# Re-spacing the previous chunk's scatters and finishes during the last MoE chunk, with the matching PSUM bank rotation of the second expert matmul

A Trainium2 kernel in raw Bass, reviewed for correctness before it was run.

## The reference

~~~python
import numpy as np
import jax
import jax.numpy as jnp
def _softmax(x, axis=-1):
    return jax.nn.softmax(x, axis=axis)
def _gelu(x):
    return jax.nn.gelu(x, approximate=True)
def _silu(x):
    return jax.nn.silu(x)
def _sigmoid(x):
    return jax.nn.sigmoid(x)
def _layernorm(x, axis=-1, eps=1e-05):
    m = jnp.mean(x, axis=axis, keepdims=True)
    v = jnp.var(x, axis=axis, keepdims=True)
    return (x - m) / jnp.sqrt(v + eps)
def _scatter_add(tgt, idx, src, axis=0):
    return tgt.at[idx].add(src)
def _segment_sum(src, seg, n):
    return jax.ops.segment_sum(src, seg, n)
kernel_name = 'mk_adj_ffn_d1_adj_r2_1f863c'
def setup_inputs(seed: int=0):
    np.random.seed(seed)
    _w = jnp.asarray
    def _rec_inputs():
        import jax
        import jax.numpy as jnp
        _gk = jax.random.key(seed)
        x = -0.0002928 + 1 * jax.random.normal(jax.random.fold_in(_gk, 1), (32, 256, 256), jnp.float32)
        _a = jax.random.bernoulli(jax.random.fold_in(_gk, 2), 0.0625, (256, 256))
        adj = _a.astype(jnp.int32)
        return (x, adj)
    x, adj = _rec_inputs()
    def _L0_gnn_setup():
        import jax, jax.numpy as jnp
        import numpy as np
        D_MODEL = 256
        NUM_HEADS = 8
        D_HEAD = D_MODEL // NUM_HEADS
        B, N = (4, 1024)
        key = jax.random.key(seed)
        ks = jax.random.split(key, 10)
        s = 1.0 / np.sqrt(D_MODEL)
        inp = {'h': jax.random.normal(ks[0], (B, N, D_MODEL), dtype=jnp.float32), 'adj': jax.random.randint(ks[1], (N, N), 0, 2, dtype=jnp.int32), 'Wq': jax.random.uniform(ks[2], (D_MODEL, D_MODEL), jnp.float32, -s, s), 'bq': jax.random.uniform(ks[3], (D_MODEL,), jnp.float32, -s, s), 'Wk': jax.random.uniform(ks[4], (D_MODEL, D_MODEL), jnp.float32, -s, s), 'bk': jax.random.uniform(ks[5], (D_MODEL,), jnp.float32, -s, s), 'Wv': jax.random.uniform(ks[6], (D_MODEL, D_MODEL), jnp.float32, -s, s), 'bv': jax.random.uniform(ks[7], (D_MODEL,), jnp.float32, -s, s), 'Wo': jax.random.uniform(ks[8], (D_MODEL, D_MODEL), jnp.float32, -s, s), 'bo': jax.random.uniform(ks[9], (D_MODEL,), jnp.float32, -s, s)}
        return inp
    _L0_gnn_all = _L0_gnn_setup()
    _L0_gnn_in = {k: v for k, v in _L0_gnn_all.items() if k in ('Wq', 'bq', 'Wk', 'bk', 'Wv', 'bv', 'Wo', 'bo')}
    del _L0_gnn_all
    def _L0_ffn_setup():
        import jax, jax.numpy as jnp
        import numpy as np
        NEXPERTS = 16
        key = jax.random.key(seed)
        k1, k2, k3, k4 = jax.random.split(key, 4)
        B, S, D = (4, 1024, 256)
        E, Sets, F = (16, 4, 32)
        scale = 0.02
        return {'x': jax.random.normal(k1, (B, S, D), dtype=jnp.float32), 'controller': jax.random.normal(k2, (D, E, Sets), dtype=jnp.float32) * scale, 'f1': jax.random.normal(k3, (D, E, Sets, F), dtype=jnp.float32) * scale, 'f2': jax.random.normal(k4, (E, Sets, F, D), dtype=jnp.float32) * scale}
    _L0_ffn_all = _L0_ffn_setup()
    _L0_ffn_in = {k: v for k, v in _L0_ffn_all.items() if k in ('controller', 'f1', 'f2')}
    del _L0_ffn_all
    return {'x': x, 'adj': adj, 'L0_gnn_Wq': _L0_gnn_in['Wq'], 'L0_gnn_bq': _L0_gnn_in['bq'], 'L0_gnn_Wk': _L0_gnn_in['Wk'], 'L0_gnn_bk': _L0_gnn_in['bk'], 'L0_gnn_Wv': _L0_gnn_in['Wv'], 'L0_gnn_bv': _L0_gnn_in['bv'], 'L0_gnn_Wo': _L0_gnn_in['Wo'], 'L0_gnn_bo': _L0_gnn_in['bo'], 'L0_ffn_controller': _L0_ffn_in['controller'], 'L0_ffn_f1': _L0_ffn_in['f1'], 'L0_ffn_f2': _L0_ffn_in['f2']}
def reference(x, adj, L0_gnn_Wq, L0_gnn_bq, L0_gnn_Wk, L0_gnn_bk, L0_gnn_Wv, L0_gnn_bv, L0_gnn_Wo, L0_gnn_bo, L0_ffn_controller, L0_ffn_f1, L0_ffn_f2):
    import jax
    import jax.numpy as jnp
    def _L0_gnn_ref(h, adj, Wq, bq, Wk, bk, Wv, bv, Wo, bo):
        import jax, jax.numpy as jnp
        import numpy as np
        D_MODEL = 256
        NUM_HEADS = 8
        D_HEAD = D_MODEL // NUM_HEADS
        B, N = (4, 1024)
        b, n, _ = h.shape
        def split_heads(x):
            return x.reshape(b, n, NUM_HEADS, D_HEAD).transpose(0, 2, 1, 3)
        q = split_heads(h @ Wq.T + bq)
        k = split_heads(h @ Wk.T + bk)
        v = split_heads(h @ Wv.T + bv)
        scale = 1.0 / np.sqrt(D_HEAD)
        scores = jnp.einsum('bhqd,bhkd->bhqk', q, k) * scale
        mask = (adj == 0)[None, None, :, :]
        scores = jnp.where(mask, -jnp.inf, scores)
        attn = jax.nn.softmax(scores, axis=-1)
        out = jnp.einsum('bhqk,bhkd->bhqd', attn, v)
        out = out.transpose(0, 2, 1, 3).reshape(b, n, D_MODEL)
        return out @ Wo.T + bo
    def _L0_ffn_ref(x, controller, f1, f2):
        import jax, jax.numpy as jnp
        import numpy as np
        NEXPERTS = 16
        B, S, D = x.shape
        t = NEXPERTS
        grouped = x.reshape(B, S // t, t, D)
        cont_logits = jnp.einsum('bgtd,des->bgtes', grouped, controller)
        tie = jnp.linspace(0.0, 1e-06, t, dtype=x.dtype).reshape(t, 1, 1)
        cont_logits = cont_logits + tie
        cont_perm = (cont_logits == jnp.max(cont_logits, axis=-3, keepdims=True)).astype(x.dtype)
        intermediate = jnp.einsum('bgtd,desf->bgtesf', grouped, f1)
        inner = jnp.einsum('bgtesf,bgtes->bgesf', intermediate, cont_perm)
        inner = jax.nn.relu(inner)
        inter2 = jnp.einsum('bgesf,esfd->bgesd', inner, f2)
        result = jnp.einsum('bgesd,bgtes->bgtd', inter2, cont_perm)
        return result.reshape(B, S, D)
    x = x + _L0_gnn_ref(_layernorm(x, axis=-1), adj, L0_gnn_Wq, L0_gnn_bq, L0_gnn_Wk, L0_gnn_bk, L0_gnn_Wv, L0_gnn_bv, L0_gnn_Wo, L0_gnn_bo)
    x = x + _L0_ffn_ref(_layernorm(x, axis=-1), L0_ffn_controller, L0_ffn_f1, L0_ffn_f2)
    return x
_drawn_inputs = setup_inputs
def setup_inputs(seed=0):
    import zlib
    import numpy as np
    out = dict(_drawn_inputs(seed))
    spreads = {}
    factors = {'L0_gnn_bq': 28.886, 'L0_gnn_bk': 64.0, 'L0_gnn_bv': 2.804}
    for name, (base, spread) in spreads.items():
        noise = np.random.default_rng([zlib.crc32(name.encode()), seed]).standard_normal(out[name].shape)
        drawn = base * np.exp(spread * noise) if base else spread * noise
        out[name] = jnp.asarray(drawn.astype(out[name].dtype))
    for name, factor in factors.items():
        out[name] = (out[name] * factor).astype(out[name].dtype)
    return out
~~~

## The kernel before

This version passed the check below.

Parts that the change does not touch are left out, as marked.

~~~python
from contextlib import ExitStack
import numpy as np
import concourse.bass as bass
from concourse import mybir
F32 = mybir.dt.float32
F32R = mybir.dt.float32r
BF16 = mybir.dt.bfloat16
I32 = mybir.dt.int32
ALU = mybir.AluOpType
ACT = mybir.ActivationFunctionType
AX = mybir.AxisListType
P = 128
HEADS = 8
EPS = 1e-5
MASKED = 3.0e38
HIGHEST = 3.4e38
T = 16
def gnn_moe_kernel(nc, x, adj, Wq, bq, Wk, bk, Wv, bv, Wo, bo, controller, f1, f2, out):
    B, N, D = x.shape
    DH = D // HEADS
    KT = D // P
    QT = N // P
    G = HEADS * DH // P
    HPG = P // DH
    PAIRS = HEADS // 2
    SCALE = float(1.0 / np.sqrt(DH))
    TILES = B * N // P
    ES = controller.shape[1] * controller.shape[2]
    F = f1.shape[3]
    CT = 16
    CHUNKS = TILES // CT
    UT = 4
    UNITS = CT // UT
    GPT = P // T
    CG = CT * GPT
    CP = CG // 2
    QUADS = ES // 4
    TWOS = QUADS // 2
    SLOTS = 5
    QUARTERS = P // 32
    NORMS = 4
    REGIONS = 7
    AHEAD = 2
    RELUS = 4
    assert D == 2 * P and N == 2 * P and DH == 32 and ES == 64 and F == 32 and CG == P and B % 4 == 0
    HALF = ES // 2
    scratch = nc.dram_tensor("scratch", (2, CHUNKS * CG, HALF * D), F32, kind="Internal").ap()
# ... lines 48 to 57 left out
    with ExitStack() as ctx:
        def sb(name, shape, dt=F32):
            return ctx.enter_context(nc.sbuf_tensor(name, shape, dt))
        def sem(name):
            return ctx.enter_context(nc.semaphore(name))
# ... lines 63 to 88 left out
        def place(name, shape, dt=F32):
            v = nc.alloc_sbuf_tensor_at(name, shape, dt, offset=at[0])
            at[0] += int(np.prod(shape[1:])) * (2 if dt == BF16 else 4)
            return v
        parts = place("parts", [P, 2, 4, G, N], F32R)
# ... lines 94 to 96 left out
        WT = place("WT", [P, 4, KT, D])
# ... lines 98 to 103 left out
        OT = place("OT", [P, G, N])
# ... lines 105 to 112 left out
        XS = place("XS", [P, KT, ES, CG])
        stage = place("stage", [P, SLOTS, 4, D])
        h2, permT = [None] * NORMS, [None] * REGIONS
        h2[3] = place("h2_3", [P, UT, D])
        for r in (6, 2, 5, 4, 3):
# ... lines 118 to 126 left out
        LT = place("LT", [P, UT * P // 2])
        XT = XS[:, :, :, :].rearrange("p k r (b g) -> p (k r b g)", g=4)\
            .rearrange("p (k b two r g) -> p k b two r g", k=KT, two=2, r=ES, g=4)
        XR = stage
        assert max(at[0], attention_end) <= nc.sbuf_usable_end
        banks = ctx.enter_context(nc.psum_tensor("bank", [P, 8, 512], F32))
        bank = [banks[:, i, :] for i in range(8)]
        S = bank[0:3]
        PTb = bank[4:6]
        Ob = bank[6]
        M = (bank[7], bank[3])
# ... lines 138 to 191 left out
        def in_loop(n):
            return not isinstance(n, int)
        def batches(eng, body):
            body(0, 0, False)
# ... lines 196 to 201 left out
        def xbatch(v, b):
            return v[:, b * QT:b * QT + QT, :] if isinstance(b, int) else v[:, bass.ds(b * QT, QT), :]
        def xtile(i):
            return X1[:, i, :] if isinstance(i, int) else X1[:, bass.ds(i, 1), :].rearrange("p o d -> p (o d)")
        def prev(b):
            return b - 1
# ... lines 208 to 215 left out
        def stack_landed(b, par, j):
            if isinstance(b, int) and b == 0 and j == 2:
                return first_stack, 64
            apart = 64 if par == 0 and j == 2 else 0
            return stacked[par][j], (64 * (b // 2 + 1) if isinstance(b, int) else (b - par) * 32 + 64) - apart
        def s_bank(n):
            return S[n % 3]
        def selected(c, k, r):
            return XS[:, k, r, :] if c < CHUNKS - 1 else XT[:, k, :, :, r, :]
        LOWS, HIGHS = UT - 1, UT + 1
        def lows(n, t):
# ... lines 227 to 230 left out
            return (4, 6, 0)[(2 * t + hf) % 3]
        def copy_selected(copy, c, tile, hf):
            b = pair_of(tile % UT, hf)
            if c == CHUNKS - 1:
                return copy(XT[:, :, tile, :, :, 2 * hf:2 * hf + 2],
                            banks[:, b:b + 2, 0:2 * P].rearrange("p j (k two e) -> p k two e j", k=KT, two=2))
            first = GPT * tile + 4 * hf
            return copy(XS[:, :, :, first:first + 4].rearrange("p k e (j two) -> p k e j two", two=2),
                        banks[:, b:b + 2, 0:2 * P].rearrange("p j (k two e) -> p k e j two", k=KT, two=2))
        def weight_bank(w):
            return bank[(0, 1, 2, 6)[w]]
        def out_bank(s):
            return bank[6 + s % 2]
        def turned_products(q, hf):
            b = second_bank(CHUNKS - 1, q // 2, hf)
            first = row_of(4 * q + 2 * hf)
            return XT[:, :, :, :, first:first + 3:2, :].rearrange("p k b two r g -> p r (k b) two g"), \
                banks[:, b:b + 2, q % 2 * D:q % 2 * D + D].rearrange("p j (s two g) -> p j s two g", two=2, g=4)
        def turned_columns(i, j, k):
            return XT[:, k, i, :, :, j].rearrange("p two r -> p (two r)")
        def turned_bank(i, hf):
            return bank[2 * (i % 3) + hf]
        def save_turned(copy, i, hf):
            return copy(stage[:, i % SLOTS, 2 * hf:2 * hf + 2, :].rearrange("p j d -> p (j d)"), turned_bank(i, hf)[:, :])
        def scatters(u):
            return ((), (0, 1), (2, 3), (4, 5))[u]
        LATE = (6, 7)
        ROUNDS = ((0, (0, 1)), (5, (2, 3)), (9, (4, 5)), (13, (6, 7)))
        def region(n):
            return n % REGIONS
        def chosen(tile, j):
            return permT[region(tile // UT)][:, (tile % UT * 4 + j) * 32:(tile % UT * 4 + j) * 32 + 32]
        def second_bank(c, w, hf):
            if c < CHUNKS - 1 or w < len(LATE):
                return 4 + 2 * hf
            return (2, 4, 6)[(2 * (w - len(LATE)) + hf) % 3]
        def products(c, q, hf):
            b = 4 + 2 * hf
            return stage[:, quad_slot(c, q), 2 * hf:2 * hf + 2, :], banks[:, b:b + 2, q % 2 * D:q % 2 * D + D]
        def stack_rows(par, j, r):
            chosen = (slice(0, 3, 2), slice(0, 4, 3), slice(1, 3, 1), slice(1, 4, 2))[r]
            src = parts[32 * j:32 * j + 32, par, :, :, :].rearrange("p s g n -> p s (g n)")
            return stack[32 * r:32 * r + 32, par, j, :, :].bitcast(F32), src[:, chosen, :].bitcast(F32)
        def spread_quarter(a):
            return rbc[:, a, :], turned[32 * a:32 * a + 32, 0, :].unsqueeze(1).broadcast_to([32, 4, P])
        def quad_turn(c, q):
            return c * (QUADS + CT) + q
        def tile_turn(c, tile):
            return c * (QUADS + CT) + QUADS + tile
        def quad_slot(c, q):
            return quad_turn(c, q) % SLOTS
        def tile_slot(c, tile):
            return tile_turn(c, tile) % SLOTS
        def turns_of(turn, tiles):
            return sum(1 for t in range(turn % SLOTS, turn + 1, SLOTS) if (t % (QUADS + CT) >= QUADS) == tiles)
        def arrived(c, tile):
            return turns_of(tile_turn(c, tile), True) * 32
        def landed(c, q):
            return turns_of(quad_turn(c, q), False) * 16
        def tiles_read(c, tile):
            return c * CT + tile + 1
        @block.sync
        def _(sp):
            def load_x(b, par):
                if in_loop(b) or (b - par) * 8 > 0:
                    sp.wait_ge(x_in[par], (b - par) * 8)
                sp.dma_start(xbatch(X1, b), xbatch(xt, b)).then_inc(x_in[par], 16)
            def stack_parts(b, par):
                sp.wait_ge(q_saved, b + 1)
                sp.wait_ge(k_saved, b + 1)
                for j in range(HPG):
                    for r in range(4):
                        if not (isinstance(b, int) and b == 0 and (j == 0 and r > 1 or j == 2)):
                            sp.dma_start(*stack_rows(par, j, r)).then_inc(stacked[par][j], 16)
            def spread_rows(b, quarters=range(QUARTERS)):
# ... lines 306 to 335 left out
            def gather(c, tile, half):
                if tile >= SLOTS and half == 0:
                    sp.wait_ge(sc_ready, tiles_read(c, tile - SLOTS))
                slot = tile_slot(c, tile)
# ... lines 340 to 347 left out
            EARLY = 4
# ... lines 349 to 367 left out
        def _(pool):
# ... lines 369 to 385 left out
            def spread_reciprocals(b):
                pool.wait_ge(rsum_done, b + 1)
                if in_loop(b) or b > 0:
                    pool.wait_ge(turn_done, b)
                every = [P, G * QT * HPG, 32 // HPG]
# ... lines 391 to 398 left out
            def refine(b):
                X, Y, A, C = (root[:, j, :] for j in range(4))
# ... lines 401 to 427 left out
            def batch(b, par, last):
                if in_loop(b) or b > 0:
                    spread_reciprocals(prev(b))
                if par == 1 and (in_loop(b) or b + 4 < B):
                    refine(b)
                add_bo(b, par, last)
                if isinstance(b, int) and b == B - 2:
                    pool.wait_ge(ctl_in, 16)
                    nc.gpsimd.tensor_copy(ctl[:, :, :].rearrange("p k (e half) -> p k half e", half=2),
# ... lines 437 to 460 left out
        def _(pe):
# ... lines 462 to 512 left out
            def scores(b, par, n):
                pr, t = divmod(n, 2)
                if t == 0:
                    pe.wait_ge(*stack_landed(b, par, pr))
                before = n - 3 if n > 2 else (-2, -1, -3)[n]
                if in_loop(b) or b * 8 + before + 1 > 0:
                    pe.wait_ge(max_done, b * 8 + before + 1)
                for h in range(2):
# ... lines 521 to 525 left out
            def p_transpose(b, h):
                pr = h // 2
                if h % 2 == 0:
                    pe.wait_ge(exp_done, b * 8 + 2 * pr + 2)
                if in_loop(b) or b * 4 + pr > 0:
                    pe.wait_ge((pt_dve, pt_act)[h % 2], b * 4 + pr)
                for k in range(QT):
# ... lines 533 to 536 left out
            def pv(b, par, g, into=Ob):
                pe.wait_ge((pt_dve, pt_act)[g], b * 4 + 4)
                if g == 0:
                    if in_loop(b) or b > 0:
                        pe.wait_ge(onorm_done, b)
                    pe.wait_ge(v_saved, b + 1)
# ... lines 543 to 549 left out
            def o_project(b, last=False):
                pe.wait_ge(onorm_done, b + 1)
                if not last:
                    pe.wait_ge(q_saved, b + 3)
                for t in range(QT):
# ... lines 555 to 597 left out
            def batch(b, par, last):
                first = isinstance(b, int) and b == 0
                late = isinstance(b, int) and b >= B - 2
                if not (first or last):
                    k_project(b + 1)
                scores(b, par, 0)
                if first:
                    pe.wait_ge(bias_done, 1)
                scores(b, par, 1)
                if not first:
                    p_transpose(prev(b), 6)
                    p_transpose(prev(b), 7)
                if last:
                    pe.wait_ge(res_done, b - 1)
                    unit_transpose(0, (M[0], M[1]))
                if not last:
                    q_project(b + 1)
                if not first:
                    pv(prev(b), 1 - par, 0)
                    pv(prev(b), 1 - par, 1)
# ... lines 618 to 622 left out
                if last:
                    pe.wait_ge(ctl_done, 1)
                    logits(0, M[0])
                if not last:
                    v_project(b + 1)
                scores(b, par, 5)
# ... lines 629 to 632 left out
                if last:
                    one_hot_transpose(0, M[0])
                if not late:
                    h_transpose(b + 2)
                if not first:
                    o_project(prev(b), last)
                p_transpose(b, 4)
# ... lines 640 to 650 left out
            def select(n, t):
# ... lines 652 to 654 left out
                if tile == 0:
                    pe.wait_ge(perm_done, AHEAD)
                if t == 0 and n > 0 and n % UNITS == 0:
                    pe.wait_ge(st_dve, n // UNITS * QUADS)
                    pe.wait_ge(st_act, n // UNITS * QUADS)
                for hf in range(2):
                    if t == 0 and n > 0:
                        pe.wait_ge((sel_dve, sel_act)[hf], (lows(n, 0), highs(n, 0))[hf])
                    elif (t, hf) == (1, 0) and n + AHEAD < CHUNKS * UNITS:
                        pe.wait_ge(h2T_saved, n + AHEAD + 1)
                    elif (t, hf) == (1, 0):
                        pe.wait_ge(sel_act, highs(n - 1, 3))
                    elif (t, hf) == (1, 1):
                        pe.wait_ge(sel_dve, lows(n, 0) + 1)
                    elif (t, hf) == (2, 0):
                        pe.wait_ge(sel_act, highs(n, 0) + 1)
                    elif (t, hf) == (2, 1):
                        pe.wait_ge(sel_dve, lows(n, 1) + 1)
                    elif (t, hf) == (3, 0):
                        pe.wait_ge(sel_act, highs(n, 1) + 1)
                    elif (t, hf) == (3, 1):
                        pe.wait_ge(sel_act, highs(n, 2) + 1)
                    for k in range(KT):
                        for j in (2 * hf, 2 * hf + 1):
                            r = slice(32 * j, 32 * j + 32)
                            last = nc.tensor.matmul(bank[pair_of(t, hf) + j % 2][:, k * P:k * P + P], h2[n % NORMS][r, t, k * P:k * P + P],
                                                    permR[r, n % 2, t * P:t * P + P], start=True, stop=True)
                    last.then_inc((sel_low, sel_ready)[hf], 1)
            def expand(c, w):
                if w > 1:
                    pe.wait_ge(in_dve, c * TWOS + w - 1)
                for i in range(2):
                    q = 2 * w + i
                    for k in range(KT):
                        for j in range(4):
                            last = nc.tensor.matmul(bank[w % 2][32 * j:32 * j + 32, i * CG:i * CG + CG],
                                                    f1s[:, k, 4 * q + j, :], selected(c, k, row_of(4 * q + j)),
                                                    start=(k == 0), stop=(k == KT - 1))
                last.then_inc(in_ready, 1)
            def contract(c, w):
                n = c * TWOS + w
                pe.wait_ge(in_dve, n + 1)
                if c == CHUNKS - 1 and w == len(LATE):
                    pe.wait_ge(fin_done, c * (CT // 2))
                    pe.wait_ge(st_act, 2 * n)
                elif c == CHUNKS - 1 and w > len(LATE):
                    pe.wait_ge(st_act, 2 * n)
                    pe.wait_ge(st_dve, 2 * (n - 1))
                elif n > 0:
                    pe.wait_ge(st_act, 2 * n)
                    pe.wait_ge(st_dve, 2 * n)
                for i in range(2):
                    q = 2 * w + i
                    if c == CHUNKS - 1:
                        for k in range(KT):
                            for j in range(4):
                                r = slice(32 * j, 32 * j + 32)
                                last = nc.tensor.matmul(bank[second_bank(c, w, j // 2) + j % 2][:, i * D + k * P:i * D + k * P + P],
                                                        f2s[r, q, k * P:k * P + P], inner[r, 2 * (w % RELUS) + i, :],
                                                        start=True, stop=True)
                    else:
                        for j in range(4):
                            r = slice(32 * j, 32 * j + 32)
                            last = nc.tensor.matmul(bank[4 + j][:, i * D:i * D + D],
                                                    inner[r, 2 * (w % RELUS) + i, :], f2s[r, q, :],
                                                    start=True, stop=True)
                last.then_inc(f2_ready, 1)
            def turn_back(i):
                if i == 0:
                    pe.wait_ge(st_dve, CHUNKS * QUADS)
# ... lines 725 to 734 left out
            def scatter_last(s):
                pe.wait_ge(t_dve, 2 * s + 2)
                pe.wait_ge(t_act, 2 * s + 2)
                if s > 1:
                    pe.wait_ge(fin_done, (CHUNKS - 1) * (CT // 2) + s - 1)
                for tt in range(2):
                    for j in range(4):
                        i = 2 * s + tt
                        last = nc.tensor.matmul(out_bank(s)[32 * j:32 * j + 32, tt * D:tt * D + D],
                                                chosen((CHUNKS - 1) * CT + i, j), stage[:, i % SLOTS, j, :],
                                                start=True, stop=True)
                    last.then_inc(sc_ready, 1)
            def scatter(c, s):
                n = c * (CT // 2) + s
                if n > 0:
                    pe.wait_ge(fin_done, n)
                for tt in range(2):
                    tile = 2 * s + tt
                    pe.wait_ge(gathered[tile_slot(c, tile)], arrived(c, tile))
                    for j in range(4):
                        last = nc.tensor.matmul(bank[3][32 * j:32 * j + 32, tt * D:tt * D + D],
                                                chosen(c * CT + tile, j), XR[:, tile_slot(c, tile), j, :],
                                                start=True, stop=True)
                    last.then_inc(sc_ready, 1)
            def unit(c, u):
                n = c * UNITS + u
                ahead = n + AHEAD < CHUNKS * UNITS
                pairs = scatters(u) if c > 0 else ()
                if ahead:
                    if n > 0:
                        pe.wait_ge(sel_act, highs(n - 1, 3))
                    unit_transpose(n + AHEAD)
                select(n, 0)
                if n + 1 < CHUNKS * UNITS:
                    one_hot_transpose(n + 1)
                if n == 0:
                    o_project(B - 1, True)
                select(n, 1)
                if pairs:
                    scatter(c - 1, pairs[0])
                if ahead:
                    logits(n + AHEAD)
                select(n, 2)
                select(n, 3)
                if pairs:
                    scatter(c - 1, pairs[1])
            def experts(c):
                pe.wait_ge(sel_dve, (c + 1) * UNITS * LOWS)
                pe.wait_ge(sel_act, (c + 1) * UNITS * HIGHS)
                if c == 0:
                    pe.wait_ge(ffn_in, 16 * 2)
                expand(c, 0)
                for w in range(TWOS):
                    if w + 1 < TWOS:
                        expand(c, w + 1)
                    if c > 0 and w < len(LATE):
                        scatter(c - 1, LATE[w])
                    contract(c, w)
            for c in range(CHUNKS):
                for u in range(UNITS):
                    unit(c, u)
                experts(c)
            for first, pairs in ROUNDS:
                for i in range(first, min(first + (4 if first else SLOTS), CT)):
                    turn_back(i)
                for s in pairs:
                    scatter_last(s)
        @block.scalar
        def _(act):
            for w, W in enumerate((Wq, Wk)):
                act.dma_start(wtmp[:, 2 * w:2 * w + 2, :], W.rearrange("(t p) i -> p t i", p=P)).then_inc(w_in[w], 16)
            for t, b in ((bqs, bq), (bks, bk), (bvs, bv)):
                act.dma_start(t[:, :], b.rearrange("(g p) -> p g", p=P), allow_slow_non_contiguous=True).then_inc(b_in, 16)
            for w, W in ((2, Wv), (3, Wo)):
                act.dma_start(wtmp[:, 2 * w:2 * w + 2, :], W.rearrange("(t p) i -> p t i", p=P)).then_inc(w_in[w], 16)
            act.dma_start(bob[:, :, :], bo.partition_broadcast(P).unsqueeze(1).broadcast_to([P, 2, D])).then_inc(bo_in, 16)
            def save_weight(w):
                act.wait_ge(wt_ready, w + 1)
                nc.scalar.mul(WT[:, w, :, :], weight_bank(w)[:, :], -SCALE if w == 0 else 1.0).then_inc(wt_saved, 1)
            def save_h2T(n, ks=(bank[0], bank[1])):
                act.wait_ge(h2T_ready, n + 1)
# ... lines 816 to 824 left out
            def apply_norm(b, par):
                c = QT * par
                act.wait_ge(root_done, b + 1)
                if in_loop(b) or b > 0:
                    act.wait_ge(hT_ready, b)
                for t in range(QT):
# ... lines 831 to 833 left out
            def save_v(b, par):
                act.wait_ge(v_ready, b + 1)
                if in_loop(b) or b > 1:
                    act.wait_ge(pv_ready, 2 * b - 2)
                nc.scalar.copy(Vs[:, par, :, :], M[0][:, :].rearrange("p (t d) -> p t d", t=QT)).then_inc(v_saved, 1)
            def save_high(b, par, which, ready, bias, done):
                act.wait_ge(ready, b + 1)
                if which == 1 or isinstance(b, int) and b == 0:
                    for j in range(HPG):
                        if in_loop(b) or b > 1:
                            act.wait_ge(*stack_landed(b - 2, par, j))
                for g in range(G):
# ... lines 846 to 852 left out
            def exps(b, n):
                pr, t = divmod(n, 2)
                if n == 0:
                    if in_loop(b) or b > 0:
                        act.wait_ge(rsum_done, b)
                act.wait_ge(max_done, b * 8 + n + 1)
# ... lines 859 to 863 left out
            def save_pt(b, h):
                act.wait_ge(pt_ready, b * 8 + h + 1)
                if in_loop(b) or 2 * b + h % 2 - 1 > 0:
                    act.wait_ge(pv_ready, 2 * b + h % 2 - 1)
                nc.scalar.copy(PTs[:, h, :], PTb[h % 2][:, :]).then_inc(pt_act, 1)
# ... lines 869 to 886 left out
            def batch(b, par, last):
                first = isinstance(b, int) and b == 0
                late = isinstance(b, int) and b >= B - 2
                if not last:
                    save_k(b + 1, 1 - par)
                if not first:
                    save_pt(prev(b), 7)
                if not late:
                    apply_norm(b + 2, par)
                exps(b, 0)
                if last:
                    save_h2T(0, (M[0], M[1]))
                if not last:
                    save_q(b + 1, 1 - par)
                exps(b, 1)
                exps(b, 2)
                save_pt(b, 1)
                exps(b, 3)
                if not last:
                    save_v(b + 1, 1 - par)
                exps(b, 4)
                exps(b, 5)
                if not late:
                    save_hT(b + 2)
                save_pt(b, 3)
# ... lines 912 to 962 left out
        def _(dve):
# ... lines 964 to 973 left out
            def root_step(i, variance, buffer):
                X, Y, A, C = (buffer[:, j, :] for j in range(4))
                if i == 0:
                    return nc.vector.tensor_scalar(X, variance, EPS, None, ALU.add)
                if i == 1:
                    return nc.vector.tensor_scalar(Y.bitcast(I32), X.bitcast(I32), -0.5, float(0x5f3759df),
# ... lines 980 to 985 left out
            ROOT_STEPS = 11
# ... lines 987 to 993 left out
            def sums_of(b):
                for half in range(2):
                    dve.wait_ge(x_in[half], (b // 2) * 16 + 16 if isinstance(b, int) else b * 8 + 16)
                mark(nc.vector.memset(newt[:, :], 0.0))
                for t in range(2 * QT):
# ... lines 999 to 1013 left out
            def first_step(i, b):
# ... lines 1015 to 1018 left out
                else:
                    nc.vector.scalar_tensor_tensor(shift[:, own], mv[:, own, 0], -1.0, root[:, 1, own], ALU.mult, ALU.mult)\
                        .then_inc(root_done, 1)
            def step(i, b, guess=None):
                chain_wait()
                if i == 1:
# ... lines 1025 to 1033 left out
            def save_low(b, par, which, g):
# ... lines 1035 to 1039 left out
                if g == G - 1:
                    low.then_inc((q_saved, k_saved)[which], 1)
            def maximum(b, n, between=None):
                pr, t = divmod(n, 2)
                if t == 0:
# ... lines 1045 to 1048 left out
                for h in range(2):
                    last = nc.vector.tensor_tensor_reduce(
                        out=Ps[:, pr % 2, t, h, :], in0=s_bank(n)[:, h * N:h * N + N], in1=masks[:, t, :],
                        scale=1.0, scalar=HIGHEST, op0=ALU.add, op1=ALU.min, accum_out=nmax[:, pr % 2, t, h:h + 1])
                    if h == 0 and between is not None:
                        between()
                last.then_inc(max_done, 1)
            def save_pt(b, h):
                dve.wait_ge(pt_ready, b * 8 + h + 1)
                if in_loop(b) or 2 * b + h % 2 - 1 > 0:
                    dve.wait_ge(pv_ready, 2 * b + h % 2 - 1)
                nc.vector.tensor_copy(PTs[:, h, :], PTb[h % 2][:, :]).then_inc(pt_dve, 1)
            def reciprocals(b, between):
                dve.wait_ge(exp_done, b * 8 + 8)
                if in_loop(b) or b > 0:
                    dve.wait_ge(spread_done, b)
                nc.vector.reciprocal(rsum[:, :, :, :], sums[:, :, :, :]).then_inc(rsum_done, 1)
# ... lines 1066 to 1076 left out
            def residual(b):
# ... lines 1078 to 1080 left out
                nc.vector.tensor_tensor(xb, xb, M[1][:, :].rearrange("p (t d) -> p t d", t=QT), ALU.add)\
                    .then_inc(res_done, 1)
            def sums_of_result(b, between=None):
                dve.wait_ge(res_done, b + 1)
                nc.vector.memset(newt[:, :], 0.0)
                for t in range(QT):
                    last = nc.vector.bn_stats(stats[:, t, :], xtile(b * QT + t))
                    if t == 0 and between is not None:
                        between()
                mark(last)
            def keep_statistics(b):
                chain_wait()
                tiles = slice(b * QT, b * QT + QT) if isinstance(b, int) else bass.ds(b * QT, QT)
                nc.vector.tensor_copy(mv2[:, tiles, :], mvr[:, :, :])
            def tied_logits(n, src=bank[2]):
# ... lines 1096 to 1118 left out
            dve.wait_ge(adj_in, 16)
            link(nc.vector.tensor_scalar(adjf, adjs, 0, None, ALU.not_equal))
            link(nc.vector.tensor_reduce(nanv[:, 0, :], adjf, AX.X, ALU.max))
            link(nc.vector.reciprocal(nanv[:, 1, :], nanv[:, 0, :]))
# ... lines 1123 to 1140 left out
            FRONT = 4
            BACK = 2
            PAIR = FRONT + 2 * BACK
            assert PAIR % 2 == 0
            def batch(b, par, last):
                first = isinstance(b, int) and b == 0
                ahead = par == 1 and (in_loop(b) or b + 4 < B)
                def norm_step(i):
                    if ahead:
                        if i < 2:
                            step(i, b + 3, guess_done)
                    elif isinstance(b, int) and b == B - 3 and i < ROOT_STEPS:
                        roots_step(i, slice(0, (B - 4) * QT), early_root)
                if isinstance(b, int) and b > B - 4:
                    chain[0], chain[1] = chain[0] + chain[1], 0
                else:
                    chain[0], chain[1] = (before if first else
                                          (b - par) * (PAIR // 2) + (before - BACK + par * BACK)), 0
                maximum(b, 0)
                if not first:
                    turn(prev(b))
                    save_pt(prev(b), 6)
# ... lines 1163 to 1166 left out
                maximum(b, 1)
                if not last:
                    save_low(b + 1, 1 - par, 1, 0)
                    save_low(b + 1, 1 - par, 1, 1)
                maximum(b, 2)
                if not last:
                    save_low(b + 1, 1 - par, 0, 0)
                    save_low(b + 1, 1 - par, 0, 1)
# ... lines 1175 to 1183 left out
                if last:
                    one_hot(0)
                if not first:
                    normalise(prev(b))
                norm_step(2)
# ... lines 1189 to 1192 left out
                maximum(b, 7, lambda: norm_step(6))
                if not first:
                    residual(prev(b))
                norm_step(7)
                save_pt(b, 4)
                norm_step(8)
                if not first:
                    sums_of_result(prev(b), lambda: norm_step(9))
                    mean_variance(mvr, QT)
                norm_step(10)
                if not first:
                    keep_statistics(prev(b))
                reciprocals(b, lambda: norm_step(11))
# ... lines 1206 to 1216 left out
                mean_variance(mvr, QT)
                keep_statistics(B - 1)
                mark(nc.vector.memset(newt[:, :], 0.0))
            def save_selected(c, u, t):
                dve.wait_ge(sel_low, c * CT + u * UT + t + 1)
                copy_selected(nc.vector.tensor_copy, c, u * UT + t, 0).then_inc(sel_dve, 1)
            def late_root_steps(c, u, t):
                if c == 0 and 2 <= u * UT + t < ROOT_STEPS + 2:
                    roots_step(u * UT + t - 2, slice((B - 4) * QT, TILES), late_root)
            def finish(c, s):
                n = c * (CT // 2) + s
                dve.wait_ge(sc_ready, 2 * n + 2)
                xb = X1[:, 2 * n:2 * n + 2, :]
                product = out_bank(s) if c == CHUNKS - 1 else bank[3]
                nc.vector.tensor_tensor(xb, xb, product[:, :].rearrange("p (t d) -> p t d", t=2), ALU.add)\
                    .then_inc(fin_done, 1)
            def save_turned_half(i):
                dve.wait_ge(t_ready, i + 1)
                if i >= SLOTS:
                    dve.wait_ge(sc_ready, tiles_read(CHUNKS - 1, i - SLOTS))
                save_turned(nc.vector.tensor_copy, i, 0).then_inc(t_dve, 1)
            def unit(c, u):
                n = c * UNITS + u
                ahead = n + AHEAD < CHUNKS * UNITS
                pairs = scatters(u) if c > 0 else ()
                save_selected(c, u, 0)
                late_root_steps(c, u, 0)
                save_selected(c, u, 1)
                if n == 0:
                    last_result()
                late_root_steps(c, u, 1)
                if pairs:
                    finish(c - 1, pairs[0])
                if ahead:
                    tied_logits(n + AHEAD)
                late_root_steps(c, u, 2)
                if ahead:
                    group_maximum()
                save_selected(c, u, 3)
                late_root_steps(c, u, 3)
                if pairs:
                    finish(c - 1, pairs[1])
                if ahead:
                    one_hot(n + AHEAD)
            def experts(c):
                def save_inner(w):
                    dve.wait_ge(in_ready, c * TWOS + w + 1)
                    if w >= RELUS:
                        dve.wait_ge(f2_ready, c * TWOS + w - RELUS + 1)
                    s = 2 * (w % RELUS)
                    nc.vector.tensor_scalar(inner[:, s:s + 2, :].rearrange("p i g -> p (i g)"), bank[w % 2][:, 0:2 * CG],
                                            0.0, None, ALU.max).then_inc(in_dve, 1)
                save_inner(0)
                save_inner(1)
                for w in range(TWOS):
                    if c > 0 and w < len(LATE):
                        finish(c - 1, LATE[w])
                    dve.wait_ge(f2_ready, c * TWOS + w + 1)
                    for q in (2 * w, 2 * w + 1):
                        if c == CHUNKS - 1:
                            nc.vector.tensor_copy(*turned_products(q, 1)).then_inc(st_dve, 1)
                            continue
                        if q >= SLOTS:
                            dve.wait_ge(moved[quad_slot(c, q)], landed(c, q - SLOTS))
                        nc.vector.tensor_copy(*products(c, q, 1)).then_inc(st_dve, 1)
                    if w + 2 < TWOS:
                        save_inner(w + 2)
            for c in range(CHUNKS):
                for u in range(UNITS):
                    unit(c, u)
                experts(c)
            for first, pairs in ROUNDS:
                for i in range(first, min(first + (4 if first else SLOTS), CT)):
                    save_turned_half(i)
                for s in pairs:
                    finish(CHUNKS - 1, s)
    return nc
_INS = ['x', 'adj', 'L0_gnn_Wq', 'L0_gnn_bq', 'L0_gnn_Wk', 'L0_gnn_bk', 'L0_gnn_Wv', 'L0_gnn_bv', 'L0_gnn_Wo',
        'L0_gnn_bo', 'L0_ffn_controller', 'L0_ffn_f1', 'L0_ffn_f2']
def kernel(**inputs):
    import concourse.bacc as _bacc
# ... lines 1298 to 1300 left out
    for name in _INS:
        a = np.ascontiguousarray(inputs[name])
        arrays[f"in_{name}"] = a
        args.append(nc.dram_tensor(f"in_{name}", a.shape, mybir.dt.from_np(a.dtype), kind="ExternalInput").ap())
    shape = inputs['x'].shape
    args.append(nc.dram_tensor("out_0", shape, F32, kind="ExternalOutput").ap())
# ... lines 1307 to 1310 left out
~~~

## The change

In the last chunk the expert products stay on chip, so the staging slots do not force chunk 2's remaining scatters to come early. The change spreads them: one scatter instead of two in unit 2, pairs 3 and 4 in unit 3, and pairs 5, 6 and 7 beside expert steps 1, 2 and 3. Bank 3 therefore stays in use longer, so the three-way bank rotation of `contract` now starts at step 4 (`TWO_PAIRS`) instead of step 2. Earlier chunks keep their old schedule.

~~~diff
--- before.py
+++ after.py
@@ -251,20 +251,22 @@
         def turned_bank(i, hf):
             return bank[2 * (i % 3) + hf]
         def save_turned(copy, i, hf):
             return copy(stage[:, i % SLOTS, 2 * hf:2 * hf + 2, :].rearrange("p j d -> p (j d)"), turned_bank(i, hf)[:, :])
-        def scatters(u):
-            return ((), (0, 1), (2, 3), (4, 5))[u]
-        LATE = (6, 7)
+        def scatters(c, u):
+            return ((), (0, 1), (2, 3), (4, 5))[u] if c < CHUNKS - 1 else ((), (0, 1), (2,), (3, 4))[u]
+        def late(c, w):
+            return {0: 6, 1: 7}.get(w) if c < CHUNKS - 1 else {1: 5, 2: 6, 3: 7}.get(w)
+        TWO_PAIRS = 4
         ROUNDS = ((0, (0, 1)), (5, (2, 3)), (9, (4, 5)), (13, (6, 7)))
         def region(n):
             return n % REGIONS
         def chosen(tile, j):
             return permT[region(tile // UT)][:, (tile % UT * 4 + j) * 32:(tile % UT * 4 + j) * 32 + 32]
         def second_bank(c, w, hf):
-            if c < CHUNKS - 1 or w < len(LATE):
+            if c < CHUNKS - 1 or w < TWO_PAIRS:
                 return 4 + 2 * hf
-            return (2, 4, 6)[(2 * (w - len(LATE)) + hf) % 3]
+            return (2, 4, 6)[(2 * (w - TWO_PAIRS) + hf) % 3]
         def products(c, q, hf):
             b = 4 + 2 * hf
             return stage[:, quad_slot(c, q), 2 * hf:2 * hf + 2, :], banks[:, b:b + 2, q % 2 * D:q % 2 * D + D]
         def stack_rows(par, j, r):
@@ -693,12 +695,12 @@
                 last.then_inc(in_ready, 1)
             def contract(c, w):
                 n = c * TWOS + w
                 pe.wait_ge(in_dve, n + 1)
-                if c == CHUNKS - 1 and w == len(LATE):
+                if c == CHUNKS - 1 and w == TWO_PAIRS:
                     pe.wait_ge(fin_done, c * (CT // 2))
                     pe.wait_ge(st_act, 2 * n)
-                elif c == CHUNKS - 1 and w > len(LATE):
+                elif c == CHUNKS - 1 and w > TWO_PAIRS:
                     pe.wait_ge(st_act, 2 * n)
                     pe.wait_ge(st_dve, 2 * (n - 1))
                 elif n > 0:
                     pe.wait_ge(st_act, 2 * n)
@@ -758,9 +760,9 @@
                     last.then_inc(sc_ready, 1)
             def unit(c, u):
                 n = c * UNITS + u
                 ahead = n + AHEAD < CHUNKS * UNITS
-                pairs = scatters(u) if c > 0 else ()
+                pairs = scatters(c, u) if c > 0 else ()
                 if ahead:
                     if n > 0:
                         pe.wait_ge(sel_act, highs(n - 1, 3))
                     unit_transpose(n + AHEAD)
@@ -775,9 +777,9 @@
                 if ahead:
                     logits(n + AHEAD)
                 select(n, 2)
                 select(n, 3)
-                if pairs:
+                if len(pairs) > 1:
                     scatter(c - 1, pairs[1])
             def experts(c):
                 pe.wait_ge(sel_dve, (c + 1) * UNITS * LOWS)
                 pe.wait_ge(sel_act, (c + 1) * UNITS * HIGHS)
@@ -786,10 +788,10 @@
                 expand(c, 0)
                 for w in range(TWOS):
                     if w + 1 < TWOS:
                         expand(c, w + 1)
-                    if c > 0 and w < len(LATE):
-                        scatter(c - 1, LATE[w])
+                    if c > 0 and late(c, w) is not None:
+                        scatter(c - 1, late(c, w))
                     contract(c, w)
             for c in range(CHUNKS):
                 for u in range(UNITS):
                     unit(c, u)
@@ -1237,9 +1239,9 @@
                 save_turned(nc.vector.tensor_copy, i, 0).then_inc(t_dve, 1)
             def unit(c, u):
                 n = c * UNITS + u
                 ahead = n + AHEAD < CHUNKS * UNITS
-                pairs = scatters(u) if c > 0 else ()
+                pairs = scatters(c, u) if c > 0 else ()
                 save_selected(c, u, 0)
                 late_root_steps(c, u, 0)
                 save_selected(c, u, 1)
                 if n == 0:
@@ -1253,9 +1255,9 @@
                 if ahead:
                     group_maximum()
                 save_selected(c, u, 3)
                 late_root_steps(c, u, 3)
-                if pairs:
+                if len(pairs) > 1:
                     finish(c - 1, pairs[1])
                 if ahead:
                     one_hot(n + AHEAD)
             def experts(c):
@@ -1268,10 +1270,10 @@
                                             0.0, None, ALU.max).then_inc(in_dve, 1)
                 save_inner(0)
                 save_inner(1)
                 for w in range(TWOS):
-                    if c > 0 and w < len(LATE):
-                        finish(c - 1, LATE[w])
+                    if c > 0 and late(c, w) is not None:
+                        finish(c - 1, late(c, w))
                     dve.wait_ge(f2_ready, c * TWOS + w + 1)
                     for q in (2 * w, 2 * w + 1):
                         if c == CHUNKS - 1:
                             nc.vector.tensor_copy(*turned_products(q, 1)).then_inc(st_dve, 1)
~~~

## The check

The check is the build for the chip, then a run in the instruction-level simulator with its race detector on. The run must end, and the outputs must be finite and agree with the reference within bounds. The ways it can end:

A. it passes
B. a data race: two accesses to the same memory (SBUF, PSUM or DRAM) that nothing orders, a PSUM bank conflict among them
C. a semaphore race: a wait that different increments can meet, or an increment or clear that is not ordered with a wait and can change what the wait sees
D. deadlock or hang: instructions wait on each other for ever, whether the build finds the cycle, the simulator stops, or the run times out
E. NaN or inf turns up in an output or on the way
F. wrong values: finite, but they differ from the reference by more than the check allows
G. a read of memory that was never written or still holds another tile's data, or an access out of bounds
H. the build refuses the kernel: no space, an operand or instruction that the hardware rules do not allow, or a check of the builder such as low-precision accumulation
I. the chip stops the program with an error

## The review, before the run

The constants are CHUNKS=4, UNITS=4, TWOS=8, QUADS=16, CT=16, SLOTS=5 and REGIONS=7. Only c=3 changes; for c=1 and c=2 `scatters` and `late` return the old values.

**Order of scatter against finish.** For c=3, PE issues pairs 0,1 (u=1), 2 (u=2), 3,4 (u=3) and 5,6,7 (w=1,2,3). DVE uses the same two functions and the same `len(pairs) > 1` guard, so it finishes 0..7 in the same order. `finish` waits `sc_ready, 2 * n + 2` and `scatter` waits `fin_done, n`. Both are absolute counts and every pair still appears once: sc_ready reaches 48 and fin_done 24 before the final rounds.

**Deadlock in experts(3).**
- w=0: PE runs expand(0), expand(1) and contract(0). DVE has done save_inner(0) and save_inner(1) and waits f2_ready 25, so nothing blocks.
- w=1: scatter 5 needs fin_done 21, which finish 4 in unit 3 gives. contract(1) needs st_dve 50, and DVE makes those copies before it waits in finish 5.
- w=2: scatter 6 needs fin_done 22. contract(2) needs in_dve 27, from save_inner(2) at the end of DVE's w=0.
- w=3: scatter 7 needs fin_done 23, from finish 6 at DVE's w=2.
- w=4: contract waits fin_done 24, from finish 7, which DVE runs before waiting for f2_ready of w=3. No cycle is found.

**Gathers.** Tile t ≥ 5 waits for the scatter of tile t−5. Tiles 10–15 need tiles 5–10, which are pairs 2–5. Each precedes the pair that consumes the gather.

**Bank 3.** Scatters use it until w=3. `second_bank` first returns pair 2 (banks 2,3) at w=4, behind `pe.wait_ge(fin_done, c * (CT // 2))`.

**Rotation.** The (ACT, DVE) base banks are w=0..3: (4,6); w=4: (2,4); w=5: (6,2); w=6: (4,6); w=7: (2,4).
- w=4: banks 4,5 were last read by ACT at w=3, covered by `st_act, 2 * n`. Banks 6,7 are not touched, so omitting st_dve is right.
- w=5: banks 6,7 were last read by DVE at w=3, covered by `st_dve, 2 * (n - 1)`. Banks 2,3 were read by ACT at w=4, covered by st_act.
- w=6 and w=7 repeat this pattern.
- w=1..3 take the `elif n > 0` branch and wait for both engines.

Within one step the four j values always fall in four different banks, so two row tiles of one step do not share one.

**Tail.** The last pair now ends in banks 2–5 instead of 4–7. `turn_back(0)` reads XT rows of all 64 experts, so it needs every product from both copying engines. The st_dve wait is shown; the matching st_act wait must be in the elided lines, since the old version needed it for data too. Given both, every bank is free whatever the rotation phase.

**Stage.** In earlier chunks quads 1–4 reuse slots of tiles 12–15, which is why pairs 6 and 7 had to come at w=0,1. In chunk 3 products go to XT, and stage is next written after `turn_back`, later in PE order than scatter 7.

**permT.** Unit 15 takes region 1 from unit 8. Unit 8 serves pairs 0 and 1, still scattered in unit 13, before `one_hot_transpose(15)` in unit 14. The delayed pairs use units 9–11 (regions 2,3,4), which no later unit overwrites.

**Names.** `late` is also a local in the PE and ACT `batch` functions, but that does not shadow it in `experts`. All visible uses of `LATE` and one-argument `scatters` are replaced.

Least trust: elided ACT and SP code. A leftover `LATE` would stop the build. An ACT wait for fin_done 24 before its w=1 copies would now deadlock, because contract(2) precedes scatter 7. Neither is suggested by what is shown. Values and numerics do not change.

Chances: A 92%, B 3%, C 0.5%, D 2%, E 0.3%, F 0.7%, G 0.5%, H 0.8%, I 0.2%.

Forecast: A

## The result

The version passed the check. It also gave the right result on a Trainium2 chip.

## An earlier try

An earlier version of this change deadlocked:

~~~text
DeadlockException: Deadlock detected!
simulate(): machine quiescent with 64 timeline(s) still parked — deadlock:
  core 0 I-3851: parked on DeviceAcquire { device: Engine { engine: PE, component: WAIT_STAGE }, role: OTHER, parts: DeviceParts { mask: 65535, mode: 0 } }
  core 0 I-3851: parked on SemWait { wait: SyncWait { sync_type: semaphore, id: 169, ant_name: Some("perm_done"), wait_mode: sem_ge_imm, wait_value: Some(16), wait_reg: None }, receive_overhead_ns: 29 }
  core 0 I-3852: parked on DeviceAcquire { device: Engine { engine: PE, component: WAIT_STAGE }, role: OTHER, parts: DeviceParts { mask: 65535, mode: 0 } }
  core 0 I-3853: parked on DeviceAcquire { device: Engine { engine: PE, component: WAIT_STAGE }, role: OTHER, parts: DeviceParts { mask: 65535, mode: 0 } }
  core 0 I-3854: parked on DeviceAcquire { device: Engine { engine: PE, component: WAIT_STAGE }, role: OTHER, parts: DeviceParts { mask: 65535, mode: 0 } }
  core 0 I-3856: parked on DeviceAcquire { device: Engine { engine: PE, component: WAIT_STAGE }, role: OTHER, parts: DeviceParts { mask: 65535, mode: 0 } }
[cut]
~~~

From that version to this one:

~~~diff
--- before.py
+++ after.py
@@ -247,19 +247,19 @@
             return XT[:, :, :, :, first:first + 3:2, :].rearrange("p k b two r g -> p r (k b) two g"), \
                 banks[:, b:b + 2, q % 2 * D:q % 2 * D + D].rearrange("p j (s two g) -> p j s two g", two=2, g=4)
         def turned_columns(i, j, k):
             return XT[:, k, i, :, :, j].rearrange("p two r -> p (two r)")
         def turned_bank(i, hf):
             return bank[2 * (i % 3) + hf]
         def save_turned(copy, i, hf):
             return copy(stage[:, i % SLOTS, 2 * hf:2 * hf + 2, :].rearrange("p j d -> p (j d)"), turned_bank(i, hf)[:, :])
         def scatters(c, u):
-            return ((), (0, 1), (2, 3), (4, 5))[u] if c < CHUNKS - 1 else ((), (0,), (1, 2), (3, 4))[u]
+            return ((), (0, 1), (2, 3), (4, 5))[u] if c < CHUNKS - 1 else ((), (0, 1), (2,), (3, 4))[u]
         def late(c, w):
             return {0: 6, 1: 7}.get(w) if c < CHUNKS - 1 else {1: 5, 2: 6, 3: 7}.get(w)
         TWO_PAIRS = 4
         ROUNDS = ((0, (0, 1)), (5, (2, 3)), (9, (4, 5)), (13, (6, 7)))
         def region(n):
             return n % REGIONS
         def chosen(tile, j):
             return permT[region(tile // UT)][:, (tile % UT * 4 + j) * 32:(tile % UT * 4 + j) * 32 + 32]
         def second_bank(c, w, hf):
~~~

## Why

The run passed and the chip gave the right result. The earlier try differs from this version in one visible line, the last chunk's `scatters` table, so that line decided between deadlock and pass.

**The binding constraint: permT.** `region(n)` is `n % REGIONS` with 7 regions. Unit 15 therefore takes region 1, last held by unit 8. Unit 8 is tiles 0–3 of chunk 2, which `chosen` reads for pairs 0 and 1. DVE calls `one_hot(n + AHEAD)` at the end of each unit for which `ahead` holds, so `one_hot(15)` ends DVE's unit 13 (c=3, u=1). PE calls `one_hot_transpose(n + 1)` after `select(n, 0)`, so `one_hot_transpose(15)` stands early in PE's unit 14.

**The earlier try.** Its table gave unit 13 only pair 0 and gave pair 1 to unit 14.
- PE order in unit 14: `select(14, 0)`, `one_hot_transpose(15)`, `select(14, 1)`, then scatter 1.
- DVE order in unit 13: finish 0, then `one_hot(15)`. Finish 1 comes only in unit 14.

The tool shows a wait on `perm_done` for 16 with PE instructions parked behind it. The shown wait in `select` asks only for `AHEAD`, so 16 fits `one_hot_transpose(15)`, the last of 16 units. That wait holds back scatter 1. If `one_hot(15)` must not overwrite region 1 until scatter 1 has read it, DVE waits for PE and PE for DVE. The DVE wait and the increment of `perm_done` lie in lines left out, and the tool text is cut before any DVE entry, so this link is inferred. It fits, because the one changed line moves pair 1 back to unit 13; pair 2 moves with it, but only within unit 14.

**Why it holds now.** Scatter 1 is issued in PE's unit 13 after `select(13, 3)`. DVE runs `finish(c - 1, pairs[1])` before `one_hot(15)` in the same unit. For pair 1, n is 17, so finish waits for `sc_ready` 36, the count that includes tile 3. Region 1 is read before it is rewritten. Pairs 2–7 use units 9–11, regions 2–4, which no later unit takes, so permT does not stand against delaying them.

**Bank 3.** Scatters use it until w=3. `contract` touches pair (2,3) first at w=4, behind `pe.wait_ge(fin_done, c * (CT // 2))`, which is 24. DVE runs finish 7 at w=3 before it waits for that step's `f2_ready`. Had `TWO_PAIRS` stayed 2, contract(2) would wait for 24 while scatter 7 stood behind it on PE at w=3: a deadlock (not run).

**Rotation.** From w=4 the base banks are (2,4), (6,2), (4,6), (2,4). At w=4, banks 4,5 wait for ACT through `st_act, 2 * n`. From w=5, the bank pair last read by DVE two steps earlier is covered by `st_dve, 2 * (n - 1)`.

**Matching lists.** PE and DVE both use `scatters(c, u)`, `late(c, w)` and `len(pairs) > 1`. Keeping `if pairs:` would index `pairs[1]` of `(2,)` and stop the build with an IndexError (not run). The counts keep their meaning because the pairs keep their order 0..7.

**Not settled.** The exact DVE wait in the earlier hang, ACT's code for the expert chunks and any gain in speed are not shown.

## On a chip

The check's race detector counts a PSUM bank conflict among its races, and the run passed it; the Trainium skill's "PSUM — Partial Sum Buffer" page says that on the chip two engines meeting in one bank and quadrant raise an error status and mostly get wrong data or lose a write, with no stall. Here the chip run gave the right result, which is evidence for that run. How often it was run is not shown.

## The review in hindsight

The forecast was right. The step that decided it is the permT paragraph: "Unit 15 takes region 1 from unit 8. Unit 8 serves pairs 0 and 1, still scattered in unit 13". That is exactly the bound the earlier try crossed by moving pair 1 to unit 14.

There are two real flaws. The paragraph measured the bound against "`one_hot_transpose(15)` in unit 14" and did not mention `one_hot(15)`, which the shown DVE `unit` runs a unit earlier, right after finish 1. Which call writes permT is not visible, so both should have been checked. The review also read the region only as an overwrite question; its deadlock walk covered `experts(3)` and not the units, although the units were where the margin was smallest.

Least trust went to left-out ACT and SP code, not to the pair 1 placement, which had no unit to spare. The bank rotation and the `fin_done` 24 argument were worked out correctly with numbers.

## What to carry to other kernels

When consumers of a ring buffer are delayed, count for each slot which later producer reuses it, and find the point in every engine's program where that producer runs ahead. A late consumer can turn into a deadlock when its own engine first waits for that producer. Here pair 1 could not move by one unit, while pairs 2 to 7 had no later writer. When the last use of a PSUM bank moves later, check the step that first reuses the bank and the wait in front of it, both for order and for deadlock.
